# A change to a kernel

A Trainium2 kernel in Tile for eight cores. Each change is traced through the code before it is run; then its result is given, and at the end why.

## The inputs

From the reference program:

~~~python
kernel_name = 'mk_adaln_d2_jaxref_r8_0ebbdf'
~~~

The reference program's inputs, by name, type and shape, before any split over the cores:

~~~text
L0_attn_x: bfloat16 [8, 512, 128]
L0_attn_w_qkv: bfloat16 [384, 128]
L0_attn_w_out: bfloat16 [128, 128]
L0_attn_b_out: bfloat16 [128]
L0_ffn_gate_w: bfloat16 [8, 128]
L0_ffn_w1: bfloat16 [8, 128, 352]
L0_ffn_w2: bfloat16 [8, 352, 128]
L0_ffn_w3: bfloat16 [8, 128, 352]
L0_ffn_sw1: bfloat16 [128, 192]
L0_ffn_sw2: bfloat16 [192, 128]
L0_ffn_sw3: bfloat16 [128, 192]
L0_c: bfloat16 [8, 128]
L0_wmod: bfloat16 [128, 768]
L1_attn_wq_lat: bfloat16 [128, 32]
L1_attn_wk_lat: bfloat16 [128, 32]
L1_attn_wv_lat: bfloat16 [128, 32]
L1_attn_wq_heads: bfloat16 [32, 128]
L1_attn_wk_heads: bfloat16 [32, 128]
L1_attn_wv_heads: bfloat16 [32, 128]
L1_attn_w_proj: bfloat16 [128, 128]
L1_attn_b_proj: bfloat16 [128]
L1_ffn_Wr: bfloat16 [128, 8]
L1_ffn_W1: bfloat16 [8, 128, 128]
L1_ffn_W2: bfloat16 [8, 128, 128]
L1_c: bfloat16 [8, 128]
L1_wmod: bfloat16 [128, 768]
~~~

## The kernel

This version passes the check below. Parts that the changes do not touch are left out, as marked.

~~~python
import concourse.bass as bass
import concourse.tile as tile
from concourse import mybir
BF = mybir.dt.bfloat16
F32 = mybir.dt.float32
FR = mybir.dt.float32r
U32 = mybir.dt.uint32
I32 = mybir.dt.int32
AF = mybir.ActivationFunctionType
ALU = mybir.AluOpType
AX = mybir.AxisListType
ENG = mybir.EngineType
# ... lines 13 to 19 left out
        "L1_c": (ax, None),
    }
# ... lines 22 to 28 stand in the diff
        tc.psum_pool(name="ps", bufs=2) as pp,
        nc.allow_low_precision("bf16 matmul operands"),
        nc.allow_non_contiguous_dma("small parameter loads"),
    ):
        made = {}
        def W(name, shape, dt=BF):
            if name not in made:
                made[name] = wp.tile(shape, dt, name=name)
            return made[name]
        def T(name, shape, dt=BF, bufs=2):
# ... lines 39 to 46 stand in the diff
        wmod = [W(f"wmod{i}", [128, 768]) for i in range(2)]
        xin = ins["L0_attn_x"][0].rearrange("(t p) d -> p t d", p=128)
        S.preload_act_table_set("natural_log_exp_and_others")
        nc.sync.dma_start(out=x0[:, 0:2], in_=xin[:, 0:2])
# ... lines 51 to 65 left out
        sw2 = W("sw2", [128, 2, 128])
# ... lines 67 to 69 left out
        w2b = W("w2b", [96, 8, 128])
        fw1 = W("fw1", [128, 8, 128])
        fw2 = W("fw2", [128, 8, 128])
# ... lines 73 to 90 left out
        wr = W("wr", [128, 8])
# ... lines 92 to 99 left out
        G.affine_select(out=ident[:], in_=onesq[:], pattern=[[1, 128]], base=0,
                        channel_multiplier=-1, compare_op=ALU.is_equal, fill=0.0)
# ... lines 102 to 125 left out
        half = W("half", [128, 16], F32)
# ... lines 127 to 130 left out
        G.affine_select(out=cmask[:], in_=onesq[:], pattern=[[1, 128]], base=0,
                        channel_multiplier=-1, compare_op=ALU.is_ge, fill=0.0)
        G.memset(wpad[1][:], 0.0)
        G.memset(va[1][:, :, :, 8:9], 1.0)
        G.memset(sw1[:, 192:256], 0.0)
# ... lines 136 to 141 stand in the diff
        def silu_c(L):
            ng = W(f"ng{L}", [128, 1], F32)
            V.tensor_scalar(ng[:], cc[:, L:L + 1], -1.0, 80.0, op0=ALU.mult, op1=ALU.min)
# ... lines 145 to 151 left out
            mps = scratch()
            for i in range(6):
                P.matmul(mps[:, i:i + 1], wmod[L][:, i * 128:(i + 1) * 128], sc[:, L:L + 1], start=True, stop=True)
            yield
# ... lines 156 to 163 stand in the diff
            rs = T("rs", [128, 2], F32)[:, 0:nt]
            for t in range(nt):
                V.bn_stats(st[:, t, :], xt[:, t, :])
# ... lines 167 to 169 left out
            if on_act:
                S.activation(rs, mv[:, 0:nt, 1], AF.Ln, bias=epsb[:])
                S.activation(rs, rs, AF.Exp, scale=-0.5)
            else:
# ... lines 174 to 180 stand in the diff
                V.tensor_scalar(xh[:, t, :], xt[:, t, :], mv[:, t, 0:1], rs[:, t:t + 1],
                                op0=ALU.subtract, op1=ALU.mult)
            yield
# ... lines 184 to 191 stand in the diff
            if s == 0:
                cp(wpad[L][:, 0, :, 0:16].rearrange("p h (c d) -> p h c d", c=2),
                   w.unsqueeze(2).to_broadcast([128, 16, 2, 8]))
            else:
                cp(wpad[L][:, 1, :, 0:8], w)
        def values(L, hT, t0, on_act=False):
            vps = scratch()
            for t in range(2):
                P.matmul(vps[:, t * 128:(t + 1) * 128], hT[:, t * 128:(t + 1) * 128], wvT[L][:], start=True, stop=True)
# ... lines 201 to 206 stand in the diff
        def qk_tokens(L, hT, t0, qk, g0, ng, shift, k_act=False):
            lo = t0 * 128
            pk, pq = scratch()[:, 0:256 * ng], scratch()[:, 0:256 * ng]
            for s, p in ((1, pk), (0, pq)):
                for i in range(ng):
                    P.matmul(p[:, i * 256:i * 256 + 256], wgrp(L, s, g0 + i), hT, start=True, stop=True)
            yield
            dq, dk = (qk[s][:, g0:g0 + ng, lo:lo + 256] for s in range(2))
            r = lambda a: a.rearrange("p (a b) -> p a b", a=ng)
# ... lines 216 to 225 stand in the diff
            if k_act:
# ... lines 227 to 239 stand in the diff
                    g, j = divmod(h, 4)
                    r = slice(32 * j, 32 * j + 8)
                    s = scratch()
                    P.matmul(s[:, 0:nk * 128], qk[0][r, g, t * 128:t * 128 + 128], qk[1][r, g, 0:nk * 128],
                             start=True, stop=True)
# ... lines 245 to 255 stand in the diff
            n = nt * 128
            ls = lst[:, 4 * L + t0:4 * L + t0 + nt, :]
            V.tensor_scalar(ls, o[:, :, :, 8], 1e-37, None, op0=ALU.max)
            rc = T("rc", [128, 2, 16], F32)
            V.reciprocal(rc[:, 0:nt], ls)
            yield
# ... lines 262 to 267 stand in the diff
                P.transpose(tp[:, t * 128:(t + 1) * 128], on[:, t, :], ident[:])
# ... lines 269 to 274 stand in the diff
            for t in range(nt):
                P.matmul(y[:, t * 128:(t + 1) * 128], oT[:, t * 128:(t + 1) * 128], wo,
# ... lines 277 to 282 stand in the diff
            for t in range(nt):
                P.matmul(lg[:, t * 8:(t + 1) * 8], hT[:, t * 128:(t + 1) * 128], gT, start=True, stop=True)
            if inside:
                inside()
# ... lines 287 to 292 stand in the diff
            ss = T("ss", [128, 2], F32)[:, 0:nt]
            for t in range(nt):
                V.max(v8[:, t, :], ls[:, t, :])
            V.tensor_tensor(ex, ls, v8[:, :, 0:1].to_broadcast([128, nt, 8]), op=ALU.subtract)
# ... lines 297 to 323 left out
        def scaled(hT, cb, nt, xs, *experts):
            n = nt * 128
            ne = 512 // n
            for e in experts or range(0, 8, ne):
                p = scratch()
                for k in range(ne):
                    for t in range(nt):
                        P.matmul(p[:, k * n + t * 128:k * n + t * 128 + 128],
                                 cb[:, t, e + k:e + k + 1].to_broadcast([128, 128]), ident[:], start=True, stop=True)
# ... lines 333 to 341 stand in the diff
            n = nt * 128
            ne = 512 // n
            y = open_acc(n)
            for e in range(0, 8, ne):
                s = scratch()
                for k in range(ne):
                    P.matmul(s[:, k * n:(k + 1) * n], fw1[:, e + k, :], xs[:, e + k, :], start=True, stop=True)
                yield
# ... lines 350 to 355 stand in the diff
                for k in range(ne):
                    for t in range(nt):
                        P.matmul(y[:, t * 128:t * 128 + 128], q[:, k * n + t * 128:k * n + t * 128 + 128],
# ... lines 359 to 364 stand in the diff
            q = W(f"ql{i}", [128, 1024])
            r = W(f"rl{i}", [128, 1024])
            hid = []
            def hidden():
                for b in range(2):
                    hid.append(scratch())
                    for k in range(4):
                        P.matmul(hid[b][:, k * 128:(k + 1) * 128], fw1[:, 4 * b + k, :], hT, start=True, stop=True)
            def relu(b):
                sl = slice(512 * b, 512 * b + 512)
                if on_act:
# ... lines 376 to 381 stand in the diff
            rt = route(hT, 1, wr[:], "exp", cf[:], hidden)
            for k, _ in enumerate(rt):
# ... lines 384 to 387 left out
            ac = W(f"ac{i}", [128, 2, 128], F32)
            for b in range(2):
# ... lines 390 to 394 left out
                for k in range(4):
                    a = ac[:, k % 2, :]
                    yk, ck = y[:, k * 128:(k + 1) * 128], cf[:, 0, 4 * b + k:4 * b + k + 1]
                    if b == 0 and k == 1:
                        V.tensor_scalar(a, yk, ck, None, op0=ALU.mult)
                    else:
# ... lines 401 to 406 stand in the diff
        class Job:
# ... lines 408 to 415 stand in the diff
            def pe1(self):
                g, j0 = divmod(self.pr, 2)
                q0 = self.q0
                self.s = s = big()
                for kk in range(2):
                    kt = 2 * self.u + kk
                    for a in range(2):
                        r = slice(64 * j0 + 32 * a, 64 * j0 + 32 * a + 32)
                        P.matmul(s[:, a * 512 + kk * 256:a * 512 + kk * 256 + 256],
                                 qk0[1][r, g, kt * 128:(kt + 1) * 128], qk0[0][r, g, q0 * 128:q0 * 128 + 256],
                                 start=True, stop=True)
# ... lines 427 to 432 stand in the diff
                    for t in range(2):
                        for kk in range(2):
                            c0 = a * 512 + kk * 256 + t * 128
                            h = 2 * self.pr + a
                            P.matmul(o[:, t, h, :], self.p[:, c0:c0 + 128], va[0][:, 2 * self.u + kk, h, :],
                                     start=False, stop=self.u == 1 and kk == 1, skip_group_check=True)
        def open_o(box, nt):
            box.append(open_acc(144 * nt).rearrange("p (t h d) -> p t h d", t=nt, d=9))
        class Attn1(Job):
            def __init__(self, q0, nt, pr, box, safe):
                self.q0, self.nt, self.pr, self.box, self.safe = q0, nt, pr, box, safe
                self.blocks, c = [], 0
                for kt in range(q0 + nt):
                    f = max(kt, q0)
                    self.blocks.append((kt, c, f))
                    c += (q0 + nt - f) * 128
                self.c = c
            def pe1(self):
                g, j0 = divmod(self.pr, 2)
                self.s = s = big()
                for kt, c0, f in self.blocks:
                    w = (self.q0 + self.nt - f) * 128
                    for a in range(2):
                        r = slice(64 * j0 + 32 * a, 64 * j0 + 32 * a + 32)
                        P.matmul(s[:, a * 512 + c0:a * 512 + c0 + w], qk1[1][r, g, kt * 128:(kt + 1) * 128],
                                 qk1[0][r, g, f * 128:f * 128 + w], start=True, stop=True)
# ... lines 459 to 462 left out
            def act(self):
                if self.safe:
                    for a in range(2):
                        dv = self.diag(self.s)[:, a]
                        V.tensor_tensor(dv, dv, nmask[:].unsqueeze(1).to_broadcast([128, self.nt, 128]), op=ALU.add)
# ... lines 468 to 473 stand in the diff
                    eng = G if self.q0 == 3 and self.pr < 7 else V
                    eng.tensor_tensor(dv, dv, cmask[:].unsqueeze(1).unsqueeze(1).to_broadcast([128, 2, self.nt, 128]),
                                      op=ALU.mult)
            def pe2(self):
                o, nt, q0 = self.box[0], self.nt, self.q0
                for a in range(2):
                    for t in range(nt):
                        bl = [b for b in self.blocks if b[2] <= q0 + t]
                        for i, (kt, c0, f) in enumerate(bl):
                            cc0 = a * 512 + c0 + (q0 + t - f) * 128
                            P.matmul(o[:, t, 2 * self.pr + a, :], self.p[:, cc0:cc0 + 128], va[1][:, kt, 2 * self.pr + a, :],
                                     start=False, stop=i == len(bl) - 1, skip_group_check=True)
        class Ffn0(Job):
            def __init__(self, rows, chunks, split, box, i):
                self.rows, self.chunks, self.split, self.box, self.i, self.last = rows, chunks, split, box, i, i == 12
            def pe1(self):
                r = self.rows
                if self.i % 3 == 2:
                    self.s1, self.s3 = scratch(), scratch()
                else:
                    s = big()
                    self.s1, self.s3 = s[:, 0:512], s[:, 512:1024]
                for i, (a, _, _, h, _) in enumerate(self.chunks):
# ... lines 497 to 502 stand in the diff
                S.activation(self.sl[0:r], self.s1[0:r], AF.Silu)
# ... lines 504 to 509 stand in the diff
                if self.split:
# ... lines 511 to 516 stand in the diff
                    for t in range(2):
                        P.matmul(y[:, t * 128:t * 128 + 128], self.g[0:r, i * 256 + t * 128:i * 256 + t * 128 + 128], c[4],
                                 start=False, stop=self.last and i == 1, skip_group_check=True)
        def ffn0_jobs(hT, xs, box, splits):
            todo = [(128, [(sw1[:, c * 128:c * 128 + 128], sw3[:, c * 128:c * 128 + 128], hT, hT, sw2[:, c, :])
                           for c in range(2)])]
            for e in range(0, 8, 2):
                for k in range(2):
                    todo.append((128, [(w1[:, e + k, c * 128:(c + 1) * 128], w3[:, e + k, c * 128:(c + 1) * 128],
                                        xs[:, e + k, :], hT, w2a[:, 8 * c + e + k, :]) for c in range(2)]))
                todo.append((96, [(w1[:, e + k, 256:352], w3[:, e + k, 256:352], xs[:, e + k, :], hT, w2b[:, e + k, :])
                                  for k in range(2)]))
# ... lines 529 to 594 stand in the diff
        gB = W("gB", [128, 4, 128], F32)
        def prep0():
            tps = scratch(BF)
            for i in (1, 0, 2):
                P.transpose(tps[:, i * 128:(i + 1) * 128], wqkv[:, i, :], ident[:])
            yield
# ... lines 601 to 606 stand in the diff
            for L in range(2):
                for i, k in enumerate((2, 5)):
                    P.matmul(gps[:, (2 * L + i) * 128:(2 * L + i + 1) * 128],
# ... lines 610 to 613 left out
            gbf = gB[:].rearrange("p a b -> p (a b)")
# ... lines 615 to 643 stand in the diff
            P.transpose(tp3[0:96, 128:256], wlat[:].rearrange("p a b -> p (a b)"), ident[:])
            yield
# ... lines 646 to 651 stand in the diff
                r = slice(32 * i, 32 * i + 32)
                P.matmul(p[:, 0:128], latT[r, :], whd[r, :], start=True, stop=True)
                yield
                if i < 2:
# ... lines 656 to 661 stand in the diff
        xc = W("xc", [128, 4, 128], F32)
        yo1 = W("yo1", [128, 384])
        yo2 = W("yo2", [128, 130])
        qk0 = [W(f"qk0{s}", [128, 4, 512], FR) for s in range(2)]
# ... lines 666 to 668 left out
        xs0 = [W(f"xs0{i}", [128, 8, 256]) for i in range(2)]
        xs1 = [W("xs10", [128, 8, 256])]
        def layers(safe, early_send=None):
            sh0, sh1 = ("max", "max") if safe else ("self", "none")
            hT = [W(f"hTa{i}", [128, 256], FR) for i in range(2)]
            h1 = [W(f"h1{i}", [128, 256]) for i in range(2)]
# ... lines 675 to 765 stand in the diff
                yield from project(1, o[0], t0, nt, wos[1][:], bo[1], xb[:, t0:t0 + nt, :], xc[:, t0:t0 + nt, :])
                yield from layer_norm(xc[:, t0:t0 + nt, :], nt, modc[:, 1, 4:5], modc[:, 1, 3:4], h4[i][:], on_act)
                if i:
# ... lines 769 to 802 stand in the diff
        def check(sl, col):
# ... lines 804 to 815 left out
        def gather(ev, yo):
            with tc.collective(replica_groups=groups, shared_outs=[ev[:]], sems=1) as col:
                (recv,) = col.sems
                inc = col.remote_dma_broadcast_einops(ev[:], yo[:], remote_sem=recv, repeat="R p f -> S p R f")
# ... lines 820 to 838 left out
        with tc.tile_critical(name="flag", done={(rd, 5): [flag]}):
            val = nc.values_load(flag[0:1, 0:1], min_val=0, max_val=1)
            for eng in (nc.sync, S, P, V, G):
                eng.sem_inc(rd, 1)
# ... lines 843 to 855 left out
~~~

## The check

Each version is built for the chip and then run in the instruction-level simulator with its race detector on. The run must end, and the outputs must be finite and agree with the reference within bounds. A version can fail by a data race, a semaphore race, a deadlock, NaN or inf, wrong values, a read of memory that it has not written, or a refusal by the build. The simulator fills memory that was never written with NaN and refuses most reads of bytes that still belong to an earlier tile. Tile gives a tile its slot at its first write; tiles of one tag take their slots in the order in which the code first writes them, while other ready work may be reordered; a deadlock over slots is found when the kernel is built.

## Change 1, to the kernel above

~~~diff
--- before.py
+++ after.py
@@ -22,7 +22,44 @@
 def kernel(tc: tile.TileContext, ins: dict, outs: list) -> None:
     nc = tc.nc
     out = outs[0]
-    V, S, P, G = nc.vector, nc.scalar, nc.tensor, nc.gpsimd
+    clock = {"V": 0.0, "S": 0.0, "P": 0.0, "G": 0.0}
+    state = {"rec": None, "pe": 1.2, "act": None}
+    def cost(e, name, args, kw):
+        o = kw.get("out", args[0])
+        n = 1
+        for d in o.shape[1:]:
+            n *= d
+        if e == "P":
+            src = kw.get("rhs", args[2]) if name == "matmul" else args[1]
+            c = n / state["pe"] * (4 if src.dtype == F32 else 1)
+            return c / 2 if name == "matmul" and src.shape[0] == 32 else max(c, 27)
+        if e == "S":
+            f = args[2] if name == "activation" else AF.Copy
+            load = 0
+            if f in (AF.Silu, AF.Exp, AF.Ln) and (f == AF.Silu) != state["act"]:
+                state["act"], load = f == AF.Silu, 1283
+            return load + 55 + 0.833 * n
+        ins_ = [a for a in list(args[1:]) + list(kw.values()) if hasattr(a, "dtype") and hasattr(a, "shape")]
+        if e == "G":
+            if kw.get("op") == ALU.pow:
+                return 320 + 165 * n
+            return 60 + n * (2.1 if name == "tensor_tensor" else 1.1)
+        psum = any("PSUM" in str(a.space) for a in ins_)
+        if psum or name in ("bn_stats", "scalar_tensor_tensor", "select") or any(a.dtype in (F32, FR) and len(ins_) > 1 for a in ins_):
+            return 65 + 1.04 * n + (60 if n < 64 else 0)
+        return 125 if n < 64 else 70 + 0.53 * n
+    class Eng:
+        def __init__(self, key, eng):
+            self.key, self.eng = key, eng
+        def __getattr__(self, name):
+            f = getattr(self.eng, name)
+            def call(*args, **kw):
+                if state["rec"] is not None:
+                    state["rec"].append((self.key, name, f, args, kw))
+                    return None
+                return f(*args, **kw)
+            return call
+    V, S, P, G = Eng("V", nc.vector), Eng("S", nc.scalar), Eng("P", nc.tensor), Eng("G", nc.gpsimd)
     with (
         tc.sbuf_pool(name="w", bufs=1) as wp,
         tc.sbuf_pool(name="a", bufs=2) as ap_,
@@ -39,8 +76,17 @@
             return ap_.tile(shape, dt, name=name, tag=name, bufs=bufs)
         def PS(name="m", shape=(128, 512), dt=F32):
             return pp.tile(list(shape), dt, name=name, tag=name, bufs={"m": 4, "s": 2}[name])
+        want = {"m": 0, "s": 0}
+        left = {"m": 4, "s": 2}
+        avail = {"m": [0.0] * 4, "s": [0.0] * 2}
         def big():
+            want["s"] += 1
             return PS("s", (128, 1024))
+        def free(tag, n=1):
+            if state["rec"] is not None:
+                state["rec"].append(("free", tag, None, (n,), {}))
+            else:
+                left[tag] += n
         x0 = W("x0", [128, 4, 128])
         wqkv = W("wqkv", [128, 3, 128])
         cc = W("cc", [128, 2])
@@ -136,6 +182,7 @@
         G.memset(sw3[:, 192:256], 0.0)
         G.memset(sw2[64:128, 1, :], 0.0)
         def scratch(dt=F32):
+            want["m"] += 1
             return PS("m", (128, 512 if dt == F32 else 1024), dt)[:, 0:512]
         sc = W("sc", [128, 2])
         modc = W("modc", [128, 2, 6], F32)
@@ -156,8 +203,8 @@
             V.tensor_copy(modc[:, L, :], mps[:, 0:6])
             V.tensor_scalar(modc[:, L].rearrange("p (a b) -> p a b", b=3)[:, :, 1],
                             mps[:, 0:6].rearrange("p (a b) -> p a b", b=3)[:, :, 1], 1.0, None, op0=ALU.add)
-        def layer_norm(xt, nt, scale, shift, hT, on_act):
-            full = hT.dtype == FR
+            free("m")
+        def norm_rows(xt, nt, full, on_act, box):
             dt = F32 if full else BF
             st = T("st", [128, 2, 6], F32)
             mv = T("mv", [128, 2, 2], F32)
@@ -174,7 +221,6 @@
                 ve = T("ve", [128, 2], F32)
                 G.tensor_scalar(ve[:, 0:nt], mv[:, 0:nt, 1], EPS, None, op0=ALU.add)
                 G.tensor_tensor(rs, ve[:, 0:nt], mhalf[:, 0:nt], op=ALU.pow)
-                yield
             yield
             xh = T("xhf" if full else "xh", [128, 2, 128], dt)
             for t in range(nt):
@@ -184,8 +230,17 @@
             tp = scratch(dt)
             for t in range(nt):
                 P.transpose(tp[:, t * 128:(t + 1) * 128], xh[:, t, :], (identf if full else ident)[:])
-            yield
-            V.tensor_scalar(hT, tp[:, 0:nt * 128], scale, shift, op0=ALU.mult, op1=ALU.add)
+            box.append(tp)
+        def norm_mod(box, nt, scale, shift, hT):
+            V.tensor_scalar(hT, box[0][:, 0:nt * 128], scale, shift, op0=ALU.mult, op1=ALU.add)
+            free("m")
+            return
+            yield
+        def layer_norm(xt, nt, scale, shift, hT, on_act):
+            box = []
+            yield from norm_rows(xt, nt, False, on_act, box)
+            yield
+            yield from norm_mod(box, nt, scale, shift, hT)
             yield
         def pad(L, s, w, cp):
             w = w.rearrange("p (h d) -> p h d", d=8)
@@ -201,6 +256,7 @@
             yield
             (S.copy if on_act else V.tensor_copy)(va[L][:, t0:t0 + 2, :, 0:8],
                                                   vps[:, 0:256].rearrange("p (t h d) -> p t h d", t=2, d=8))
+            free("m")
             yield
         def wgrp(L, s, g):
             return wpad[L][:, s, 4 * g:4 * g + 4, :].rearrange("p a b -> p (a b)")
@@ -216,10 +272,11 @@
             if shift == "none":
                 (S.copy if k_act else V.tensor_copy)(dk, r(pk))
                 V.tensor_copy(dq, r(pq))
-                yield
+                free("m", 2)
                 return
             if shift == "max":
                 V.tensor_scalar(dq, r(pq), rowq[:], None, op0=ALU.mult)
+                free("m")
             else:
                 f = T("f", [128, 512], F32)[:, 0:256 * ng]
                 V.tensor_scalar(f, pq, rows[:], rowq[:], op0=ALU.mult, op1=ALU.add)
@@ -227,13 +284,14 @@
                 S.activation(dk, r(pk), AF.Identity, bias=rown[:])
             else:
                 V.tensor_scalar(dk, r(pk), rown[:], None, op0=ALU.add)
+            free("m")
             if shift == "self":
                 yield
                 V.tensor_tensor(dq, r(f), r(pq), op=ALU.mult)
-            yield
+                free("m")
         def true_max(L, qk, tiles):
             for t in tiles:
-                z = T("z", [128, 4, 128], F32, bufs=1)
+                z = T(f"z{t}", [128, 4, 128], F32, bufs=1)
                 V.memset(z[:], 0.0)
                 nk = 4 if L == 0 else t + 1
                 for h in range(16):
@@ -245,11 +303,14 @@
                     if L == 1:
                         V.tensor_tensor(s[:, t * 128:t * 128 + 128], s[:, t * 128:t * 128 + 128], nmaskq[:], op=ALU.add)
                     V.tensor_reduce(z[:, g, 32 * j + 8:32 * j + 9], s[:, 0:nk * 128], axis=AX.X, op=ALU.max)
+                    free("m")
+                    yield
                 zt = scratch()
                 for g in range(4):
                     P.transpose(zt[:, g * 128:(g + 1) * 128], z[:, g, :], identf[:])
                 d = qk[0][:, :, t * 128:t * 128 + 128]
                 V.tensor_tensor(d, d, zt.rearrange("p (a b) -> p a b", a=4), op=ALU.add)
+                free("m")
                 yield
         lst = W("lst", [128, 8, 16], F32)
         def project(L, o, t0, nt, wo, bo, xin, xout):
@@ -262,6 +323,7 @@
             on = T("on", [128, 2, 128])
             V.tensor_tensor(on[:, 0:nt].rearrange("p t (h d) -> p t h d", d=8), o[:, :, :, 0:8],
                             rc[:, 0:nt].unsqueeze(3).to_broadcast([128, nt, 16, 8]), op=ALU.mult)
+            free("m")
             yield
             tp = scratch(BF)
             for t in range(nt):
@@ -269,6 +331,7 @@
             yield
             oT = T("oT", [128, 256])
             V.tensor_copy(oT[:, 0:n], tp[:, 0:n])
+            free("m")
             yield
             y = scratch()
             P.matmul(y[:, 0:n], orow[:], bo[:, 0:n], start=True, stop=False, skip_group_check=True)
@@ -277,6 +340,7 @@
                          start=False, stop=t == nt - 1, skip_group_check=True)
             yield
             V.tensor_tensor(xout, y[:, 0:n].rearrange("p (t d) -> p t d", d=128), xin, op=ALU.add)
+            free("m")
             yield
         def route(hT, nt, gT, exp_on, out, inside=None):
             lg = scratch()
@@ -287,6 +351,7 @@
             yield
             ls = T("ls", [128, 2, 8], F32)[:, 0:nt]
             V.tensor_copy(ls, lg[:, 0:nt * 8].rearrange("p (a b) -> p a b", b=8))
+            free("m")
             v8 = T("v8", [128, 2, 8], F32)[:, 0:nt]
             ix = T("ix", [128, 2, 8], U32)[:, 0:nt]
             ex = T("ex", [128, 2, 8], F32)[:, 0:nt]
@@ -333,9 +398,10 @@
                 yield
                 V.tensor_tensor(xs[:, e:e + ne, :], hT.unsqueeze(1).to_broadcast([128, ne, n]),
                                 p.rearrange("p (a b) -> p a b", a=ne), op=ALU.mult)
+                free("m")
                 yield
         def open_acc(n):
-            y = PS()[:, 0:n]
+            y = scratch()[:, 0:n]
             P.matmul(y, orow[:], zrow[:, 0:n], start=True, stop=False, skip_group_check=True)
             return y
         def ffn1(xs, nt, xin, xout):
@@ -350,6 +416,7 @@
                 q = T("q", [128, 512])
                 r = T("r", [128, 512])
                 S.activation(r[:], s[:], AF.Relu)
+                free("m")
                 yield
                 (V if e % 4 else G).tensor_tensor(q[:], r[:], r[:], op=ALU.mult)
                 yield
@@ -359,6 +426,7 @@
                                  fw2[:, e + k, :], start=False, stop=e + k == 7, skip_group_check=True)
             yield
             V.tensor_tensor(xout, y.rearrange("p (t d) -> p t d", d=128), xin, op=ALU.add)
+            free("m")
             yield
         def ffn1_one(i, hT, xin, xout, on_act):
             cf = W(f"cf{i}", [128, 1, 8], F32)
@@ -376,6 +444,7 @@
                     S.activation(r[:, sl], hid[b], AF.Relu)
                 else:
                     V.tensor_scalar(r[:, sl], hid[b], 0.0, None, op0=ALU.max)
+                free("m")
             def square(b):
                 sl = slice(512 * b, 512 * b + 512)
                 (V if b == 0 and on_act else G).tensor_tensor(q[:, sl], r[:, sl], r[:, sl], op=ALU.mult)
@@ -401,6 +470,7 @@
                         V.scalar_tensor_tensor(a, yk, ck, xin if b == 0 and k == 0 else a, op0=ALU.mult, op1=ALU.add)
                     if k == 1:
                         yield
+                free("m")
                 yield
             V.tensor_tensor(xout, ac[:, 0, :], ac[:, 1, :], op=ALU.add)
             yield
@@ -408,8 +478,18 @@
             need = ()
             begin = None
             after = None
-            def dve(self):
-                pass
+            dve = None
+            def run(self):
+                if self.begin:
+                    self.begin()
+                self.pe1()
+                yield
+                self.act()
+                yield
+                if self.dve:
+                    self.dve()
+                    yield
+                self.pe2()
         class Attn0(Job):
             def __init__(self, q0, u, pr, box):
                 self.q0, self.u, self.pr, self.box = q0, u, pr, box
@@ -427,6 +507,7 @@
             def act(self):
                 self.p = T("p", [128, 1024], bufs=4)
                 S.activation(self.p[:], self.s[:], AF.Exp, scale=128 ** -0.5)
+                free("s")
             def pe2(self):
                 o = self.box[0]
                 for a in range(2):
@@ -468,6 +549,7 @@
                 self.p = T("p", [128, 1024], bufs=4)
                 S.activation(self.p[:].rearrange("p (a b) -> p a b", a=2)[:, :, 0:self.c],
                              self.s[:].rearrange("p (a b) -> p a b", a=2)[:, :, 0:self.c], AF.Exp, scale=8 ** -0.5)
+                free("s")
             def dve(self):
                 if not self.safe:
                     dv = self.diag(self.p)
@@ -497,6 +579,8 @@
                     P.matmul(self.s1[0:r, i * 256:(i + 1) * 256], a, h, start=True, stop=True)
                 for i, (_, b, xe, _, _) in enumerate(self.chunks):
                     P.matmul(self.s3[0:r, i * 256:(i + 1) * 256], b, xe, start=True, stop=True)
+            def give(self):
+                free("m", 2) if self.i % 3 == 2 else free("s")
             def act(self):
                 r = self.rows
                 self.sl = T("sl", [128, 512], bufs=3)
@@ -504,6 +588,7 @@
                 if self.split:
                     self.h3 = T("h3c", [128, 512], bufs=3)
                     S.activation(self.h3[0:r], self.s3[0:r], AF.Copy)
+                    self.give()
             def dve(self):
                 r = self.rows
                 self.g = T("gg", [128, 512], bufs=4)
@@ -511,6 +596,7 @@
                     G.tensor_tensor(self.g[0:r], self.sl[0:r], self.h3[0:r], op=ALU.mult)
                 else:
                     V.tensor_tensor(self.g[0:r], self.sl[0:r], self.s3[0:r], op=ALU.mult)
+                    self.give()
             def pe2(self):
                 y, r = self.box[0], self.rows
                 for i, c in enumerate(self.chunks):
@@ -529,66 +615,66 @@
             jobs = [Ffn0(r, ch, i in splits, box, i) for i, (r, ch) in enumerate(todo)]
             jobs[0].begin = lambda: box.append(open_acc(256))
             return jobs
-        class Chain:
-            def __init__(self, *gens):
-                self.g = (x for gen in gens for x in gen)
-                self.done = False
-            def step(self):
-                if not self.done:
+        class Stream:
+            def __init__(self, gen, prio, deps=(), at=0.0, after=None, pe=None):
+                self.gen, self.prio, self.deps, self.ready, self.after, self.pe = gen, prio, list(deps), at, after, pe
+                self.ops, self.done, self.last = None, False, False
+                streams.append(self)
+            def peek(self):
+                if self.ops is None:
+                    state["rec"] = self.ops = []
+                    want["m"] = want["s"] = 0
                     try:
-                        next(self.g)
+                        next(self.gen)
                     except StopIteration:
-                        self.done = True
-            def drain(self):
-                while not self.done:
-                    self.step()
-        lanes = [[], []]
-        slots = ["ab", "a"]
-        def bg(place):
-            for lane, at in zip(lanes, slots):
-                if place in at:
-                    while lane and lane[0].done:
-                        lane.pop(0)
-                    if lane:
-                        lane[0].step()
-        def push(lane, *gens):
-            c = Chain(*gens)
-            lanes[lane].append(c)
-            return c
-        def finish(c):
-            for lane in lanes:
-                if c in lane:
-                    while not c.done:
-                        lane[0].drain()
-                        lane.pop(0)
-            c.drain()
-        def call(f):
-            f()
-            return
-            yield
-        def start(j):
-            for c in j.need:
-                finish(c() if callable(c) else c)
-            if j.begin:
-                j.begin()
-            j.pe1()
-        def drive(jobs):
-            start(jobs[0])
-            for k, j in enumerate(jobs):
-                if k + 1 < len(jobs):
-                    start(jobs[k + 1])
-                j.act()
-                bg("a")
-                j.dve()
-                bg("b")
-                if k:
-                    jobs[k - 1].pe2()
-                    if jobs[k - 1].after:
-                        jobs[k - 1].after()
-                bg("c")
-            jobs[-1].pe2()
-            if jobs[-1].after:
-                jobs[-1].after()
+                        self.last = True
+                    state["rec"] = None
+                    self.want = dict(want)
+            def start_time(self):
+                for d in self.deps:
+                    if not d.done:
+                        return None
+                if self.deps:
+                    self.ready = max([self.ready] + [d.ready for d in self.deps])
+                    self.deps = []
+                self.peek()
+                t = self.ready
+                for tag, n in self.want.items():
+                    if n > left[tag]:
+                        return None
+                    if n:
+                        t = max(t, sorted(avail[tag])[n - 1])
+                for o in self.ops:
+                    if o[0] != "free":
+                        return max(t, clock[o[0]])
+                return t
+            def issue(self, t):
+                for tag, n in self.want.items():
+                    left[tag] -= n
+                    avail[tag] = sorted(avail[tag])[n:]
+                end, prev = t, None
+                if self.pe:
+                    state["pe"] = self.pe
+                for e, name, f, args, kw in self.ops:
+                    if e == "free":
+                        left[name] += args[0]
+                        avail[name] += [end] * args[0]
+                        continue
+                    f(*args, **kw)
+                    b = max(t, clock[e])
+                    if prev not in (None, e) and prev != "P":
+                        b = max(b, end + 120)
+                    prev = e
+                    clock[e] = b + cost(e, name, args, kw)
+                    end = max(end, clock[e])
+                self.ready = end + 150
+                self.ops = None
+                if self.last:
+                    self.done = True
+                    streams.remove(self)
+                    if self.after:
+                        self.after()
+        streams = []
         wos = [W(f"wos{i}", [128, 128]) for i in range(2)]
         bos = [W(f"bos{i}", [1, 2, 128]) for i in range(2)]
         gT = W("gT", [128, 8])
@@ -601,6 +687,7 @@
             pad(0, 1, tps[:, 128:256], S.copy)
             pad(0, 0, tps[:, 0:128], S.copy)
             S.copy(wvT[0][:], tps[:, 256:384])
+            free("m")
             yield
         def prep_gates():
             gps = scratch()
@@ -615,29 +702,36 @@
             V.tensor_scalar(gsg[:], gps, 0.0, -0.5, op0=ALU.is_ge, op1=ALU.add)
             yield
             V.scalar_tensor_tensor(gbf, gsg[:], 4.0, gps, op0=ALU.mult, op1=ALU.mult)
+            free("m")
             yield
             V.scalar_tensor_tensor(gbf, gbf, 0.5, gsg[:], op0=ALU.max, op1=ALU.mult)
             tp2 = scratch(BF)
             P.transpose(tp2[:, 0:128], wout[:], ident[:])
             yield
             V.tensor_tensor(wos[0][:], gB[:, 0, :], tp2[:, 0:128], op=ALU.mult)
+            free("m")
             for L in range(2):
                 V.tensor_tensor(bos[L][:], gB[0:1, 2 * L, :].unsqueeze(1).to_broadcast([1, 2, 128]),
                                 brow[:, L, :].unsqueeze(1).to_broadcast([1, 2, 128]), op=ALU.mult)
             yield
             G.tensor_tensor(wos[1][:], gB[:, 2, :], wproj[:], op=ALU.mult)
-            gbc = lambda p, r, n: gB[0:p, r, :].unsqueeze(1).to_broadcast([p, n, 128])
-            V.tensor_tensor(sw2[:], sw2[:], gbc(128, 1, 2), op=ALU.mult)
-            yield
+            yield
+            for e in range(0, 8, 4):
+                G.tensor_tensor(w2b[:, e:e + 4], w2b[:, e:e + 4], gbc(96, 1, 4), op=ALU.mult)
+                yield
+            G.tensor_tensor(sw2[:], sw2[:], gbc(128, 1, 2), op=ALU.mult)
+            yield
+            for e in range(0, 8, 4):
+                G.tensor_tensor(fw2[:, e:e + 4], fw2[:, e:e + 4], gbc(128, 3, 4), op=ALU.mult)
+                yield
+        def gbc(p, r, n):
+            return gB[0:p, r, :].unsqueeze(1).to_broadcast([p, n, 128])
+        def prep_fold():
             for e in range(0, 8, 4):
                 for c in (0, 8):
                     V.tensor_tensor(w2a[:, c + e:c + e + 4], w2a[:, c + e:c + e + 4], gbc(128, 1, 4), op=ALU.mult)
                     yield
-                V.tensor_tensor(w2b[:, e:e + 4], w2b[:, e:e + 4], gbc(96, 1, 4), op=ALU.mult)
-                yield
-            for e in range(0, 8, 4):
-                G.tensor_tensor(fw2[:, e:e + 4], fw2[:, e:e + 4], gbc(128, 3, 4), op=ALU.mult)
-                yield
+                    yield
         def prep1():
             tp3 = scratch(BF)
             P.transpose(tp3[:, 0:8], gw[:], ident[0:8, 0:8])
@@ -646,6 +740,7 @@
             V.tensor_copy(gT[:], tp3[:, 0:8])
             latT = W("latT", [96, 128])
             V.tensor_copy(latT[:], tp3[0:96, 128:256])
+            free("m")
             yield
             for i in range(3):
                 p = scratch()
@@ -656,6 +751,7 @@
                     pad(1, i, p[:, 0:128], V.tensor_copy)
                 else:
                     V.tensor_copy(wvT[1][:], p[:, 0:128])
+                free("m")
                 yield
         xa = W("xa", [128, 4, 128], F32)
         xb = W("xb", [128, 4, 128], F32)
@@ -675,91 +771,80 @@
             h3 = [W(f"h3{i}", [128, 256]) for i in range(2)]
             h4 = [W(f"h4{i}", [128, 256 if i == 0 else 128]) for i in range(3)]
             c0 = [W(f"c0{i}", [128, 2, 8]) for i in range(2)]
-            cf = [W("cf0", [128, 2, 8], F32)]
-            c1 = [W("c10", [128, 2, 8])]
+            cf = W("cf0", [128, 2, 8], F32)
+            c1 = W("c10", [128, 2, 8])
             bo = [b[:].rearrange("p a b -> p (a b)") for b in bos]
             pair = lambda x, hf: x[:, 2 * hf:2 * hf + 2, :]
-            done = {}
-            for lane in lanes:
-                lane.clear()
-            def norm0(hf):
-                return layer_norm(pair(x0, hf), 2, modc[:, 0, 1:2], modc[:, 0, 0:1], hT[hf][:], hf == 0)
+            oA, oB, yA, yB, o1, o2, o3 = [], [], [], [], [], [], []
+            state["act"] = None
+            for e in clock:
+                clock[e] = 0.0
+            clock["V"] = 0.0 if safe else 1800.0
+            A = [Attn0(0, u, pr, oA) for u in range(2) for pr in range(8)]
+            B = [Attn0(2, u, pr, oB) for u in range(2) for pr in range(8)]
+            FA = ffn0_jobs(h1[0][:], xs0[0], yA, (2, 4, 6, 8, 10, 12))
+            FB = ffn0_jobs(h1[1][:], xs0[1], yB, (3, 6, 9, 12))
+            C = [Attn1(0, 2, pr, o1, safe) for pr in range(8)]
+            D = [Attn1(2, 1, pr, o2, safe) for pr in range(8)]
+            E = [Attn1(3, 1, pr, o3, safe) for pr in range(8)]
+            for js, box, n in ((A, oA, 2), (B, oB, 2), (C, o1, 2), (D, o2, 1), (E, o3, 1)):
+                js[0].begin = lambda box=box, n=n: open_o(box, n)
+            jobs = A + B + FA + FB + C + D + E
             def qk0g(hf, g, n, k_act=False):
                 return qk_tokens(0, hT[hf][:], 2 * hf, qk0, g, n, sh0, k_act)
-            def setrate(a, b):
-                slots[:] = [a, b]
+            new = Stream
+            pre = [] if safe else [new(silu_c(0), 0, at=2900.0), new(prep0(), 1, at=3400.0)]
+            nb = [[], []]
+            n0, n1 = (new(norm_mod(nb[hf], 2, modc[:, 0, 1:2], modc[:, 0, 0:1], hT[hf][:]), 0,
+                          [new(norm_rows(pair(x0, hf), 2, True, True, nb[hf]), 2 * hf, at=(2700.0, 4300.0)[hf])] + pre[:1])
+                      for hf in range(2))
+            g00 = new(qk0g(0, 0, 1, not safe), 0, [n0] + pre[1:])
+            g01 = new(qk0g(0, 1, 1), 1, [n0, g00])
+            v0 = new(values(0, hT[0][:], 0, not safe), 1, [n0] + pre[1:])
+            g02 = new(qk0g(0, 2, 2), 1, [g01])
+            g10 = new(qk0g(1, 0, 2), 1, [n1, g02])
+            v1 = new(values(0, hT[1][:], 2), 1, [n1, v0])
+            g12 = new(qk0g(1, 2, 2), 1, [g10])
             if safe:
-                Chain(norm0(0), norm0(1), *[x for hf in range(2) for x in (values(0, hT[hf][:], 2 * hf), qk0g(hf, 0, 2), qk0g(hf, 2, 2))],
-                      true_max(0, qk0, range(4))).drain()
+                tm = new(true_max(0, qk0, range(4)), 1, [g12, v0, v1])
+                A[0].need = [tm]
+                prep = fold = None
             else:
-                a, b, c = Chain(norm0(0)), Chain(silu_c(0)), Chain(prep0())
-                for x in (b, a, b, a, c, b, c, b, a, b, a, c):
-                    x.step()
-                for x in (a, b, c):
-                    x.drain()
-                Chain(qk0g(0, 0, 1, True)).drain()
-                Chain(values(0, hT[0][:], 0, True)).drain()
-            oA, oB, yA, yB, o1, o2, o3 = [], [], [], [], [], [], []
-            A = [Attn0(0, u, pr, oA) for u in range(2) for pr in range(8)]
-            B = [Attn0(2, u, pr, oB) for u in range(2) for pr in range(8)]
-            A[0].begin = lambda: open_o(oA, 2)
-            B[0].begin = lambda: open_o(oB, 2)
-            if not safe:
-                setrate("ab", "c")
-                g1 = Chain(qk0g(0, 1, 1))
-                g1.step()
-                lanes[0].append(g1)
-                A[2].need = [g1]
-                A[4].need = [push(0, qk0g(0, 2, 2))]
-                A[8].need = [push(0, norm0(1), qk0g(1, 0, 2), values(0, hT[1][:], 2))]
-                A[12].need = [push(0, qk0g(1, 2, 2))]
-                push(0, silu_c(1), prep_gates(), prep1())
-            def chain0(hf, o):
-                key = "xy"[hf]
-                done[key] = push(1, project(0, o[0], 2 * hf, 2, wos[0][:], bo[0], pair(x0, hf), pair(xa, hf)),
-                                 layer_norm(pair(xa, hf), 2, modc[:, 0, 4:5], modc[:, 0, 3:4], h1[hf][:], False))
-                push(1, route(h1[hf][:], 2, gT[:], "tanh" if hf else "exp", c0[hf][:]))
-                for e in range(0, 8, 2):
-                    done[key, e] = push(1, scaled(h1[hf][:], c0[hf], 2, xs0[hf], e))
-            def after_A():
-                setrate("c", "ac")
-                chain0(0, oA)
-            def after_B():
-                setrate("", "ac")
-                chain0(1, oB)
-            A[15].after, B[15].after = after_A, after_B
-            B[0].need = [lambda: Chain()] if safe else []
-            FA = ffn0_jobs(h1[0][:], xs0[0], yA, (2, 4, 6, 8, 10, 12))
-            FB = ffn0_jobs(h1[1][:], xs0[1], yB, (3, 6, 9, 12))
-            for key, F in (("x", FA), ("y", FB)):
-                F[0].need = [lambda key=key: done[key]]
-                for i in range(1, 13):
-                    F[i].need = [lambda k=(key, (i - 1) // 3 * 2): done[k]]
+                A[0].need = [g00, v0]
+                A[2].need, A[4].need, A[8].need, A[12].need = [g01], [g02], [g10, v1], [g12]
+                s1 = new(silu_c(1), 3, [g12])
+                prep = new(prep_gates(), 3, [s1])
+                fold = new(prep_fold(), 3, [prep])
+                p1 = new(prep1(), 3, [g12])
+            def after_attn0(hf, o):
+                def f():
+                    a = new(project(0, o[0], 2 * hf, 2, wos[0][:], bo[0], pair(x0, hf), pair(xa, hf)), 0,
+                            [] if safe else [prep], at=jend(hf * 16 + 15))
+                    b = new(layer_norm(pair(xa, hf), 2, modc[:, 0, 4:5], modc[:, 0, 3:4], h1[hf][:], False), 0, [a])
+                    c = new(route(h1[hf][:], 2, gT[:], "tanh" if hf else "exp", c0[hf][:]), 0, [b] if safe else [b, p1])
+                    F = FB if hf else FA
+                    F[0].need = [b] if safe else [b, fold]
+                    for e in range(0, 8, 2):
+                        c = new(scaled(h1[hf][:], c0[hf], 2, xs0[hf], e), 0, [c])
+                        for i in range(1 + 3 * e // 2, 4 + 3 * e // 2):
+                            F[i].need = [c]
+                return f
             def chain1(hf, y):
                 V.tensor_tensor(pair(xb, hf), y[0].rearrange("p (t d) -> p t d", d=128), pair(xa, hf), op=ALU.add)
+                free("m")
                 yield
                 yield from layer_norm(pair(xb, hf), 2, modc[:, 1, 1:2], modc[:, 1, 0:1], h3[hf][:], False)
                 for g in (0, 2):
                     yield from qk_tokens(1, h3[hf][:], 2 * hf, qk1, g, 2, sh1)
+                    yield
                 yield from values(1, h3[hf][:], 2 * hf)
                 if safe:
+                    yield
                     yield from true_max(1, qk1, (2 * hf, 2 * hf + 1))
-            def after_FA():
-                done["l0"] = push(1, chain1(0, yA))
-            def after_FB():
-                setrate("bc", "abc")
-                done["l1"] = push(1, chain1(1, yB))
-            FA[12].after, FB[12].after = after_FA, after_FB
-            C = [Attn1(0, 2, pr, o1, safe) for pr in range(8)]
-            D = [Attn1(2, 1, pr, o2, safe) for pr in range(8)]
-            E = [Attn1(3, 1, pr, o3, safe) for pr in range(8)]
-            def begin_C():
-                open_o(o1, 2)
-            C[0].begin = begin_C
-            D[0].begin = lambda: open_o(o2, 1)
-            E[0].begin = lambda: open_o(o3, 1)
-            C[0].need = [lambda: done["l0"]]
-            D[0].need = [lambda: done["l1"]]
+            def after_ffn0(hf, y):
+                def f():
+                    (D if hf else C)[0].need = [new(chain1(hf, y), 0, at=jend(32 + 13 * hf + 12))]
+                return f
             def y1(t0, nt):
                 return yo1[:, t0 * 128:(t0 + nt) * 128].rearrange("p (t d) -> p t d", d=128)
             def chain2(i, t0, nt, o, on_act):
@@ -769,34 +854,62 @@
                     dst = yo2[:, 0:128] if i == 2 else yo1[:, 256:384]
                     yield from ffn1_one(i, h4[i][:], xc[:, t0, :], dst, on_act)
                 else:
-                    yield from route(h4[i][:], nt, wr[:], "exp", cf[i][:])
-                    G.tensor_tensor(c1[i][:], cf[i][:], half[:, 0:nt * 8].rearrange("p (a b) -> p a b", b=8), op=ALU.pow)
+                    yield from route(h4[i][:], nt, wr[:], "exp", cf[:])
+                    G.tensor_tensor(c1[:], cf[:], half[:, 0:nt * 8].rearrange("p (a b) -> p a b", b=8), op=ALU.pow)
                     yield
-                    yield
-                    yield from scaled(h4[i][:], c1[i], nt, xs1[i][:])
+                    yield from scaled(h4[i][:], c1, nt, xs1[i][:])
                     yield from ffn1(xs1[i], nt, xc[:, t0:t0 + nt, :], y1(t0, nt))
-            def after_C():
-                push(1, chain2(0, 0, 2, o1, False))
-            def after_D():
-                push(0, chain2(1, 2, 1, o2, False))
-            C[7].after, D[7].after = after_C, after_D
-            drive(A + B + FA + FB + C + D + E)
-            fin = Chain(chain2(2, 3, 1, o3, True))
-            while not fin.done:
-                fin.step()
-                for lane in lanes:
-                    while lane and lane[0].done:
-                        lane.pop(0)
-                    if lane:
-                        lane[0].step()
-                if early_send and not lanes[0] and not lanes[1]:
+            count = []
+            def sent():
+                count.append(1)
+                if len(count) == 2 and early_send:
                     early_send()
-                    early_send = None
-            for lane in lanes:
-                for c in list(lane):
-                    c.drain()
-            if early_send:
-                early_send()
+            A[15].after, B[15].after = after_attn0(0, oA), after_attn0(1, oB)
+            FA[12].after, FB[12].after = after_ffn0(0, yA), after_ffn0(1, yB)
+            C[7].after = lambda: new(chain2(0, 0, 2, o1, False), 2, at=jend(65), after=sent)
+            D[7].after = lambda: new(chain2(1, 2, 1, o2, False), 1, at=jend(73), after=sent)
+            E[7].after = lambda: new(chain2(2, 3, 1, o3, True), 0, at=jend(81))
+            ends = {}
+            def jend(k):
+                return ends.get(k, 0.0)
+            nxt = [0]
+            active = []
+            def admit():
+                while nxt[0] < len(jobs):
+                    k = nxt[0]
+                    if active and not active[-1].began:
+                        return
+                    j = jobs[k]
+                    boundary = {16: 0, 32: 15, 45: 31, 58: 44, 66: 57, 74: 65}
+                    if k in boundary and boundary[k] and boundary[k] not in ends:
+                        return
+                    if any(not n.done for n in j.need):
+                        return
+                    def fin(k=k, j=j):
+                        ends[k] = active_by[k].ready
+                        if j.after:
+                            j.after()
+                    ffn = isinstance(j, Ffn0)
+                    st = new(j.run(), 1, list(j.need), after=fin, pe=2.0 if ffn else 1.2)
+                    st.ready = max([0.0] + [n.ready for n in j.need])
+                    st.began = False
+                    active_by[k] = st
+                    active.append(st)
+                    nxt[0] += 1
+            active_by = {}
+            while streams or nxt[0] < len(jobs):
+                admit()
+                best = None
+                for s in list(streams):
+                    t = s.start_time()
+                    if t is not None:
+                        key = (t + 100 * s.prio, s.prio)
+                        if best is None or key < best[0]:
+                            best = (key, s, t)
+                if best is None:
+                    raise RuntimeError(f"stuck {nxt} {len(streams)} {left} {[(x.prio, x.want if x.ops is not None else None) for x in streams]}")
+                best[1].began = True
+                best[1].issue(best[2])
         ev1 = W("ev1", [128, 8, 384])
         ev2 = W("ev2", [128, 8, 130])
         okt = W("okt", [128, 128], F32)
~~~

### Trace

1. Hunks, in order.
- `clock`, `state`, `cost`, `Eng`: V, S, P, G become proxies that can record calls.
- `want`, `left`, `avail`, `big`, `free`, `scratch`: a Python count of PSUM tags "m" (4) and "s" (2).
- `layer_norm` splits into `norm_rows` and `norm_mod`; `free` is added to `silu_c`, `values`, `qk_tokens`, `true_max`, `project`, `route`, `scaled`, `ffn1`, `ffn1_one`, the jobs and the preps. `true_max` gets tags `z0` to `z3`. `open_acc` goes through `scratch`.
- `Job.run` and `Ffn0.give` are new; `Chain`, `lanes`, `bg`, `drive` give way to `Stream`.
- `prep_gates` moves the `w2b` and `sw2` folds to G; `prep_fold` takes `w2a`.
- `layers` is rewired with `deps`, `need`, `after`, `boundary`, `admit`.

2. Does recording change the order that Tile sees? `peek` runs one generator step with `state["rec"]` set, so calls are stored and `None` is returned; `issue` later runs `f(*args, **kw)` in the recorded order. Tiles are created at peek, but a slot is given at first write, which happens at issue. No printed step uses a returned instruction. Outside streams `rec` is None, so `S.preload_act_table_set`, `G.memset` and `eng.sem_inc(rd, 1)` pass straight through.

3. PSUM space: "m" is 4 × 2 KiB and "s" is 2 × 4 KiB, together 16 KiB, exactly the eight banks. `free` is a scheduler count only and frees no memory. The question is whether it balances.
- `silu_c`: mps, one free. `norm_rows` tp: freed by `norm_mod`. `values`: one and one.
- `qk_tokens` takes two. "none" frees 2; "max" frees 1 after dq and 1 after dk; "self" frees 1 after dk and 1 after the last multiply, the last read of pq.
- `true_max`: one per head, one for zt. `project`: frees o (taken by `open_o`), tp and y.
- `route`: lg freed after its copy; `hidden` adds two, freed in `relu`. `scaled`: one each. `ffn1`: s per pair, y at the end. `ffn1_one`: one free per b; its allocation line is left out.
- The preps: tps, gps, tp2, tp3 and each p, one free each. yA and yB: freed in `chain1` after the read.
- Jobs: attention frees "s" in `act`. `Ffn0` with i % 3 == 2 takes two "m" and gives back 2, the others one "s"; a split job gives after the Copy, the last read of s3, an unsplit one after the V multiply.

The counts balance, so the second call of `layers` starts with 4 and 2 again. `avail` keeps old times, which shifts estimates only.

4. Can the allocator reach `raise RuntimeError(f"stuck ...")`? Holds that last across steps and still want more are the points to test.
- Start: the tps of `n0` and `n1`, mps and `prep0`'s tps make 4; each is released by a step that wants none, and `g00`'s two come afterwards.
- A and B: oA, oB and gps leave one; `prep_gates` frees gps before tp2, then `project` frees oA. `qk_tokens` needs two at once, but all four finish before B: A[12] needs `g12` and B is admitted after it.
- FA and FB: yA and yB leave two, enough for an i % 3 == 2 job, whose act and dve want nothing. `chain1` frees y in its first step.
- Tail: o3 and `ffn1`'s y leave two while `ffn1_one` wants three; E needs only "s" and `ffn1` needs one, so both end and release.

No circular wait appears.

5. Job order. A is 0–15, B 16–31, FA 32–44, FB 45–57, C 58–65, D 66–73, E 74–81. `boundary` reads 15, 31, 44, 57, 65, the last job of the group whose `after` sets the needs. `fin` sets `ends[k]` and calls `j.after()` in the same `issue`, so FA[0].need exists before job 32 is admitted. `jend(65)`, `jend(73)`, `jend(81)`, and `32 + 13 * hf + 12` = 44 or 57, match.

6. Is anything read before its write in program order?
- First trips: A[0] (pr 0, group 0, u 0) needs `g00` and `v0`. A[2] is group 1: `g01`. A[4] is group 2: `g02`. A[8] starts u = 1, key tiles 2 and 3: `g10` and `v1`. A[12]: `g12`. B follows A[15].
- `n1` depends on `silu_c(0)` through `pre[:1]`; `g00` on `prep0` through `pre[1:]`.
- `prep_gates` waits for `silu_c(1)`, so both halves of modc exist. `project` for layer 0 depends on `prep` for wos and bos. FA[0] needs `fold`, and `fold` depends on `prep`, so w2a, w2b and sw2 are all folded. `route` depends on `p1` for gT.
- Middle: FA[1..3] need `scaled` with e = 0, FA[10..12] e = 6. FA[4] is the first job of experts 2 and 3 and needs e = 2.
- C needs `chain1(0)`, D needs `chain1(1)`; E is admitted after D and reads nothing more.
- Safe: `pre` is empty, and modc and the folded weights remain from the first call. A[0] waits for `tm`, which waits for `g12`, `v0` and `v1`.

7. Rotating T tags. "p" has 4 buffers; a job takes p in `act` after "s", of which there are two, and pe2 of an older job precedes in the stream list on ties. "sl" and "h3c" have 3: two split jobs may wait for G while V serves others, but the blocked S write does not feed those G multiplies, which are ready work. "f" has one user at a time, since g00, g01, g02, g10, g12 are chained. "z0" to "z3" are each reused within one chain or after it. With three `chain2` streams at once, "ls" and "mv" (2 each) could meet a third user. `chain2(0)`, `chain2(1)` and `chain2(2)` start at the ends of C, D and E, several jobs apart, so this is possible but not shown.

8. Engine legality. The folds moved to G take w2b, sw2 and gB, all SBUF. The Trainium skill's PSUM page bars GpSimd from PSUM; `Ffn0`'s G multiply reads sl and h3c, both SBUF. `G.tensor_tensor` in `Attn1.dve` works on `self.p`, also SBUF.

9. Python paths. `norm_mod` with `return` then `yield` is a generator that ends on its first step with `last` set and its ops kept. An empty step gives a time and no instructions. `self.dve` for a safe `Attn1` makes such a step. `cost` reads positional args, and recorded calls as printed are positional. It relies on `a.space` existing on an operand, which the printed lines do not show.

10. Sending. `sent` counts the ends of chain2(0) and chain2(1), which write yo1 columns 0–255 and 256–383; only then is `early_send` called. yo2 columns 0–127 come from chain2(2), inside the same loop. Both are complete where they are sent.

11. Weighing: the only residue is slot order across T tags in the tail and the unseen `space` attribute; neither is shown to fail. The riskiest new access is the folded weights read by FA, closed by `F[0].need = [b] if safe else [b, fold]` with `fold` after `prep`. The forecast is a pass.

Verdict before the run: it passes the check (chance of passing: 74 in 100).

### Result

The version passed the check.

## Why change 1 passed

A near version deadlocked:

~~~text
concourse.bass_interp.DeadlockException: Deadlock detected!
Tile z_3734 (needed by I-3736, InstMemset from kernel.py::663) is waiting for a slot of tag 'z' (without tag= or offset=, a tile's tag is its name) of pool 'a' (bufs=1); all of that tag's slots are held by z_3713.
Tile m_3760 (needed by I-3765, InstMatmult from kernel.py::663) is waiting for a slot of tag 'm' (without tag= or offset=, a tile's tag is its name) of pool 'ps' (bufs=4); all of that tag's slots are held by m_3735, m_3740, m_3748, m_3756.
If the tiles on a line above must be live at the same time, raise bufs= for their tag or give some of them another tag.
[cut]
~~~

From that version to this one:

~~~diff
--- before.py
+++ after.py
@@ -292,5 +292,5 @@
         def true_max(L, qk, tiles):
             for t in tiles:
-                z = T("z", [128, 4, 128], F32, bufs=1)
+                z = T(f"z{t}", [128, 4, 128], F32, bufs=1)
                 V.memset(z[:], 0.0)
                 nk = 4 if L == 0 else t + 1
~~~

The place that could break is the safe call's `true_max(1, qk1, (2 * hf, 2 * hf + 1))`, run inside `chain1(0)` and `chain1(1)`. The change makes `true_max` yield after every head, so the scheduler may issue steps of the two chains alternately. FB does not wait for `chain1(0)`, and `chain1(1)` starts after FB, so the two can be in flight together.

The rule, from the code and the message: `bufs=1` gives a tag one slot, and a z tile keeps it until its last reader, the `P.transpose(zt..., z[:, g, :], identf[:])` step after sixteen heads. With one tag `z`, a second chain's `V.memset(z[:], 0.0)` waits for the first chain's z. The score tiles of its heads, whose `V.tensor_reduce` writes that z, then hold "m" slots while the first chain still needs "m". The near version's message shows both ends: `z_3734` waits on `z_3713`, and `m_3760` waits with all four "m" slots held. Which chain owns each m tile is not named; likely the waiting one holds some of them.

`T(f"z{t}", ...)` gives tiles 0 to 3 separate tags, so no memset waits on another chain's open z. Before this change `true_max` had no yield between a tile's heads, so one tile's first writes were emitted together.

On a chip. No chip run of this version is shown, and a pass in the simulator leaves that open.

The trace in hindsight. Step 7 carries the deciding fact, but only as "each reused within one chain or after it"; it never asks what one shared tag would do once a yield follows every head. Step 4 may leave `true_max` out of its holds, since each of its steps frees its "m" tile before it yields, but its "No circular wait appears" counts only the Python budget, not SBUF tags.

Step 3's "`ffn1_one`: one free per b; its allocation line is left out" and step 9's `a.space` doubt rested on unprinted lines; the build and run settle the latter, and no mismatch in the former stopped this run. Step 7's doubt about "ls" and "mv" is settled for this build's order only. Step 3's claim that `avail` "shifts estimates only" is loose: estimates choose the issue order, hence the order of first writes. Step 4's "all four" is a miscount: there are five `qk_tokens` streams before B, `g00`, `g01`, `g02`, `g10` and `g12`. Step 5 is false for job 65: `C[7].after` only starts `chain2(0)` and sets no need of E.

To carry over. When a generator gains a yield while it holds a single-buffered tile, check whether two instances can interleave, and whether the second, waiting for that tag, can hold slots of a pool that the first still needs.
